# A change to a kernel

A Trainium2 kernel in raw Bass. Each change is traced through the code before it is run; then its result is given, and at the end why.

## The inputs

The reference program's inputs, by name, type and shape:

~~~text
dense_ctx: float32 [512, 16]
ids: int32 [512, 32]
tbl_0: float32 [125000, 16]
tbl_1: float32 [12500, 16]
tbl_2: float32 [125000, 16]
tbl_3: float32 [125000, 16]
tbl_4: float32 [125000, 16]
tbl_5: float32 [1250, 16]
tbl_6: float32 [1250, 16]
tbl_7: float32 [1250, 16]
tbl_8: float32 [1000, 16]
tbl_9: float32 [1000, 16]
tbl_10: float32 [1000, 16]
tbl_11: float32 [12500, 16]
tbl_12: float32 [1250, 16]
tbl_13: float32 [125000, 16]
tbl_14: float32 [1250, 16]
tbl_15: float32 [125000, 16]
tbl_16: float32 [1250, 16]
tbl_17: float32 [125000, 16]
tbl_18: float32 [125000, 16]
tbl_19: float32 [1000, 16]
tbl_20: float32 [1000, 16]
tbl_21: float32 [1250, 16]
tbl_22: float32 [12500, 16]
tbl_23: float32 [1000, 16]
tbl_24: float32 [12500, 16]
tbl_25: float32 [12500, 16]
tbl_26: float32 [1250, 16]
tbl_27: float32 [125000, 16]
tbl_28: float32 [12500, 16]
tbl_29: float32 [1000, 16]
tbl_30: float32 [12500, 16]
tbl_31: float32 [1250, 16]
W_top1: float32 [208, 512]
b_top1: float32 [512]
W_top2: float32 [512, 256]
b_top2: float32 [256]
W_top3: float32 [256, 1]
L0_rec_W0: float32 [32, 32, 64]
L0_rec_W1: float32 [32, 64, 64]
L0_rec_W2: float32 [32, 64, 64]
~~~

## The kernel

This version passes the check below. Parts that the changes do not touch are left out, as marked.

~~~python
from contextlib import ExitStack
import numpy as np
import concourse.bass as bass
from concourse import mybir
F32 = mybir.dt.float32
I32 = mybir.dt.int32
ALU = mybir.AluOpType
ACT = mybir.ActivationFunctionType
P = 128
M = 32
D = 16
# ... lines 12 to 18 stand in the diff
LC = 4
NL = NC // LC
RING = 5
L2_ORDER = [*range(NG - LC // GC, NG), *range(NG - LC // GC)]
DEFERRED = 5
N0 = 4
# ... lines 25 to 47 stand in the diff
        def psum(name, shape):
# ... lines 49 to 64 stand in the diff
        w1_sb = sb("w1_sb", [P, NC, K])
        w2_sb = sb("w2_sb", [P, NC, K])
        wt1_sb = sb("wt1_sb", [P, 2, H1])
        fold_sb = sb("fold_sb", [P, K])
        wt2_sb = sb("wt2_sb", [P, C1, H2])
# ... lines 70 to 76 stand in the diff
        h2 = sb("h2", [P, C2, P])
        y_sb = sb("y_sb", [P, NB])
        w0_bwd_sb = x2_sb[:, 0:(N0 + FG) * K].rearrange("p (c k) -> p c k", k=K)
        acc = [psum(f"acc{n}", [P, TILE]) for n in range(2)]
# ... lines 81 to 87 stand in the diff
        ident_in = sem("ident_in")
        w0_in = sem("w0_in")
        w0b_in = sem("w0b_in")
        w1_in = sem("w1_in")
        w2_in = sem("w2_in")
        mlp_in = sem("mlp_in")
        ones_set = sem("ones_set")
        rows_ready = sem("rows_ready")
        w0_sym = sem("w0_sym")
        gathered = [sem(f"gathered{q}") for q in range(2)]
        transposed = sem("transposed")
        x0_copied = sem("x0_copied")
        x0_stored = [sem(f"x0_stored{q}") for q in range(2)]
        rep_in = sem("rep_in")
        rep_copied = sem("rep_copied")
        far_in = sem("far_in")
        own_in = [[sem(f"own_in{q}_{g}") for g in range(NL - 1)] for q in range(2)]
        first_in = sem("first_in")
        shared_in = sem("shared_in")
        ring_ready = sem("ring_ready")
        ring_used = sem("ring_used")
        far_dve = sem("far_dve")
        far_pool = sem("far_pool")
        far_used = sem("far_used")
        p2_dve = sem("p2_dve")
        p2_pool = sem("p2_pool")
        p2_used = sem("p2_used")
        x1_ready = sem("x1_ready")
        x1_b_ready = sem("x1_b_ready")
        x2_ready = sem("x2_ready")
        x2_sb_ready = sem("x2_sb_ready")
        acc_read = sem("acc_read")
        z_step = sem("z_step")
        z_last = sem("z_last")
        z_added = [sem(f"z_added{l}") for l in range(NZ)]
        z_folded = sem("z_folded")
        mlp_in_ready = sem("mlp_in_ready")
        h1_mm = sem("h1_mm")
        h1_ready = sem("h1_ready")
        h2_mm = sem("h2_mm")
        h2_ready = sem("h2_ready")
        y_mm = sem("y_mm")
        y_ready = sem("y_ready")
        y_out = sem("y_out")
        def z2_ps(i):
# ... lines 133 to 155 stand in the diff
        def p2_pool_until(p, c):
            return sum(len(pool_chunks(n)) for n in range(p)) + pool_chunks(p).index(c) + 1
        PER_PAIR = NG + G0
        def layer1_turn(p, g):
            return G0 + PER_PAIR * p + g
        def layer0_turn(p, n):
            return PER_PAIR * p + n
# ... lines 163 to 176 stand in the diff
        def _(sp):
            def wait_stored(p):
                sp.wait_ge(x0_stored[p % 2], 32 * (p // 2 + 1))
# ... lines 180 to 198 stand in the diff
                    sp.wait_ge(p2_used, NL * (p - 1) + 1)
                load_shifts(p, LC * (NL - 1), LC, shared_in)
            sp.dma_start(ids_sb[:], ids).then_inc(ids_in, 16)
            sp.dma_start(base_sb[:], row_base).then_inc(base_in, 16)
            sp.dma_start(ident[:], eye).then_inc(ident_in, 16)
            sp.dma_start(w0_sb[:], w0_fwd).then_inc(w0_in, 16)
            sp.dma_start(w0_bwd_sb, w0_bwd).then_inc(w0b_in, 16)
            sp.dma_start(w1_sb[:], w1).then_inc(w1_in, 16)
            sp.dma_start(w2_sb[:], w2).then_inc(w2_in, 16)
            sp.dma_start(wt1_sb[:, 0, :], w_top1[0:2 * K, :]).then_inc(mlp_in, 16)
            sp.dma_start(wt1_sb[0:K + ND, 1, :], w_top1[2 * K:NZ * K + ND, :]).then_inc(mlp_in, 16)
            sp.dma_start(fold_sb[:], fold).then_inc(mlp_in, 16)
            sp.dma_start(wt2_sb[:], w_top2.rearrange("(c p) n -> p c n", p=P)).then_inc(mlp_in, 16)
            sp.dma_start(wt3_sb[:], w_top3).then_inc(mlp_in, 16)
            sp.dma_start(wt1_sb[K + ND:K + ND + 1, 1, :], b_top1).then_inc(mlp_in, 16)
            sp.dma_start(bt2_sb[:], b_top2).then_inc(mlp_in, 16)
            sp.wait_ge(ones_set, 1)
            sp.dma_start(mlp_in_2d[K:K + ND, :, :], dense_t.rearrange("n (i b) -> n i b", b=P)).then_inc(mlp_in, 16)
            wait_stored(0)
            load_rep(0)
            load_shifts(0, 0, GC, first_in)
            load_shifts(0, GC, GC, own_in[0][0])
            load_far(0)
            for g in range(1, NL - 1):
                load_own(0, g)
            load_shared(0)
            wait_stored(1)
            load_rep(1)
            load_far(1)
# ... lines 228 to 236 stand in the diff
                    for g in range(NL - 1):
# ... lines 238 to 244 stand in the diff
                    if p >= 2 and jj == 0:
# ... lines 246 to 362 stand in the diff
                act.wait_ge(z_folded, 2 * i + 1)
                if i:
                    act.wait_ge(h1_mm, i)
                nc.scalar.activation(mlp_in_01[:], aux[:, 0:P], ACT.Copy).then_inc(mlp_in_ready, 1)
            def copy_z2(i):
                act.wait_ge(z_folded, 2 * i + 2)
                nc.scalar.activation(mlp_in_2d[0:K, i, :], z2_ps(i), ACT.Copy).then_inc(mlp_in_ready, 1)
            def finish_h1(i):
                act.wait_ge(h1_mm, i + 1)
                if i:
                    act.wait_ge(h2_mm, i)
                nc.scalar.activation(h1[:], h1_ps(i).rearrange("p (c n) -> p c n", n=P), ACT.Relu).then_inc(h1_ready, 1)
            def finish_h2(i):
                act.wait_ge(h2_mm, i + 1)
                if i:
                    act.wait_ge(y_mm, i)
                for c in range(C2):
                    last = nc.scalar.activation(h2[:, c, :], aux[:, TILE + P * c:TILE + P * c + P], ACT.Relu,
                                                bias=bt2_sb[:, c:c + 1])
                last.then_inc(h2_ready, 1)
            def finish_y(i):
                act.wait_ge(y_mm, i + 1)
                nc.scalar.activation(y_sb[:, i:i + 1], y_ps, ACT.Copy).then_inc(y_ready, 1)
                act.wait_ge(y_ready, i + 1)
                act.dma_start(y[i * P:i * P + P, :], y_sb[:, i:i + 1]).then_inc(y_out, 16)
            copy_x0(0)
# ... lines 389 to 398 stand in the diff
                    act.wait_ge(mlp_in_ready, 2 * i)
                    if i >= 2:
                        act.wait_ge(y_ready, i - 1)
                if q == 1 and i:
# ... lines 403 to 421 stand in the diff
                layer2_done(p)
            copy_z01(NB - 1)
            copy_z2(NB - 1)
            finish_h1(NB - 1)
            finish_h2(NB - 1)
            finish_y(NB - 1)
# ... lines 428 to 435 stand in the diff
            def layer0(p):
                q = p % 2
                dve.wait_ge(rep_copied, p + 1)
                for n in range(G0):
                    if p == 0 and n == 0:
                        dve.wait_ge(first_in, 16)
                    else:
# ... lines 443 to 450 stand in the diff
                dve.wait_ge(x1_ready, p + 1)
                for g in range(NG):
                    if g * GC // LC == NL - 1:
                        dve.wait_ge(shared_in, 16 * (p + 1))
                    else:
# ... lines 456 to 574 stand in the diff
                g = L2_ORDER[n]
                for c in range(GC):
                    if GC * g + c in pool_chunks(p):
# ... lines 578 to 584 stand in the diff
            def fold_z01(i):
# ... lines 586 to 607 stand in the diff
                    nc.tensor.matmul(h1_ps(i)[:, P * c:P * c + P], wt1_sb[:, 0, P * c:P * c + P], mlp_in_01[:],
                                     start=(c == 0), stop=False, skip_group_check=True)
            def mlp_h1_2d(i):
                rows = K + ND + 1
                for c in range(C1):
                    last = nc.tensor.matmul(h1_ps(i)[:, P * c:P * c + P], wt1_sb[0:rows, 1, P * c:P * c + P],
                                            mlp_in_2d[0:rows, i, :], start=False, stop=True, skip_group_check=True)
                last.then_inc(h1_mm, 1)
            def mlp_h1(i):
                pe.wait_ge(mlp_in_ready, 2 * i + 2)
                mlp_h1_01(i)
                mlp_h1_2d(i)
            def mlp_h2(i):
                pe.wait_ge(h1_ready, i + 1)
                for c in range(C1):
                    for n in range(C2):
                        last = nc.tensor.matmul(aux[:, TILE + P * n:TILE + P * n + P], wt2_sb[:, c, P * n:P * n + P],
                                                h1[:, c, :], start=(c == 0 and n == 0), stop=(c == C1 - 1),
                                                skip_group_check=True)
                last.then_inc(h2_mm, 1)
            def mlp_y(i):
                pe.wait_ge(h2_ready, i + 1)
                for c in range(C2):
                    last = nc.tensor.matmul(y_ps, h2[:, c, :], wt3_sb[:, c:c + 1], start=(c == 0), stop=(c == C2 - 1))
# ... lines 632 to 673 stand in the diff
            fold_z01(NB - 1)
            keep_busy(4, acc[0])
            fold_last_z2()
            pe.wait_ge(mlp_in_ready, 2 * NB - 1)
            mlp_h1_01(NB - 1)
            pe.wait_ge(mlp_in_ready, 2 * NB)
            mlp_h1_2d(NB - 1)
            keep_busy(3, acc[0])
            mlp_h2(NB - 1)
            mlp_y(NB - 1)
def layer0_rows():
    part, chunk = np.meshgrid(np.arange(P), np.arange(N0 + FG), indexing="ij")
    near = chunk < N0
    a = np.where(near, part // 4 + 4 * (part % 4), part // FG) % M
    b = np.where(near, part // 4 + FIRST_SHIFT + chunk, part // FG + HALF) % M
    used = near | (part % FG == chunk - N0)
    return M * a + b, M * b + a, used, used & (a != b)
# ... lines 691 to 699 stand in the diff
    fwd, bwd, used_fwd, used_bwd = layer0_rows()
    w0 = np.asarray(inputs["L0_rec_W0"]).reshape(M * M, K)
# ... lines 702 to 713 stand in the diff
        "w1": pair_rows(np.asarray(inputs["L0_rec_W1"])),
        "w2": pair_rows(np.asarray(inputs["L0_rec_W2"])),
        "w_top1": np.ascontiguousarray(inputs["W_top1"]),
        "b_top1": np.ascontiguousarray(np.asarray(inputs["b_top1"]).reshape(1, -1)),
        "w_top2": np.ascontiguousarray(inputs["W_top2"]),
        "b_top2": np.ascontiguousarray(np.asarray(inputs["b_top2"]).reshape(-1, P).T),
        "w_top3": np.ascontiguousarray(np.asarray(inputs["W_top3"]).reshape(-1, P).T),
        "eye": np.eye(P, dtype=np.float32),
        "fold": np.tile(np.eye(K, dtype=np.float32), (2, 1)),
    }
    nc = bacc.Bacc("TRN2", target_bir_lowering=False, num_devices=1)
    ap = {n: nc.dram_tensor(n, a.shape, mybir.dt.from_np(a.dtype), kind="ExternalInput").ap()
          for n, a in arrays.items()}
    y = nc.dram_tensor("y", (ids.shape[0], 1), F32, kind="ExternalOutput").ap()
    build(nc, ap["fold"], ap["row_base"], ap["dense_t"], ap["ids"], ap["table"], ap["w0_fwd"], ap["w0_bwd"],
# ... lines 729 to 732 left out
~~~

## The check

Each version is built for the chip and then run in the instruction-level simulator with its race detector on. The run must end, and the outputs must be finite and agree with the reference within bounds. A version can fail by a data race, a semaphore race, a deadlock, NaN or inf, wrong values, a read of memory that it has not written, or a refusal by the build. The simulator fills memory that was never written with NaN and refuses most reads of bytes that still belong to an earlier tile. The race detector takes semaphore waits and drains, with what follows from them, as order. Queue order serves between TensorE's matmuls and transposes, except in the row-tile case below; on another engine it does not order a compute instruction's write after an earlier compute instruction's read, whatever the distance. It also counts as data races, when nothing orders them, two engines on one PSUM bank and 32-partition quadrant, reads included; two matmuls from different row tiles of one tiling mode into one bank and quadrant; and two Pool instructions in which different Q7 cores both read or both write the same 16 partitions, the cores being counted from each operand's start partition. A wait on an engine's compute instruction covers its earlier compute instructions. Most reads of SBUF or PSUM bytes last written under another tensor's name are refused, padding included.

## Change 1, to the kernel above

~~~diff
--- before.py
+++ after.py
@@ -12,7 +12,7 @@
 K = 64
 TILE = 512
 PAIR = 2 * TILE
-BS = PAIR // D
+UNITS = (32, 64, 64, 64, 64, 64, 64, 64, 32)
 NC = M * K // P
 GC = 2
 NG = NC // GC
@@ -25,23 +25,35 @@
 G0 = N0 // GC
 HALF = M // 2
 FG = P // HALF
-FC = PAIR // FG
+FC_MAX = PAIR // FG
 ROWS = M + HALF
 SLOT = ROWS * PAIR
-FJ = M // 2
+FJ_MAX = M // 2
+FJS = tuple(M * n // P for n in UNITS)
 H1 = 512
 H2 = 256
 FIRST_SHIFT = 12
 def slot_shift(i):
     return (FIRST_SHIFT + i) % NC
+def width(u):
+    return D * UNITS[u]
+def first_gather(u):
+    return sum(FJS[:u])
+def mlp_block(u):
+    if 1 <= u < len(UNITS) - 2:
+        return (u - 1) // 2, 64 * ((u - 1) % 2)
+    return len(UNITS) // 2 - 1, {0: 0, len(UNITS) - 2: 32, len(UNITS) - 1: 96}[u]
+def mlp_stage(u):
+    return ((u - 1) // 2, (u - 1) % 2) if u else (0, 0)
 def build(nc, fold, row_base, dense_t, ids, table, w0_fwd, w0_bwd, w1, w2, w_top1, b_top1, w_top2, b_top2, w_top3, eye, y):
-    NP = ids.shape[1]
-    NB = NP // 2
+    NU = len(UNITS)
+    NB = sum(UNITS) // P
+    NJ = sum(FJS)
     ND = dense_t.shape[0]
     C1 = H1 // P
     C2 = H2 // P
     NZ = 3
-    x0_dram = nc.dram_tensor("x0_scratch", (NP, ROWS, PAIR), F32, kind="Internal").ap()
+    x0_dram = nc.dram_tensor("x0_scratch", (NU, ROWS, PAIR), F32, kind="Internal").ap()
     with ExitStack() as ctx:
         def sb(name, shape, dt=F32):
             return ctx.enter_context(nc.sbuf_tensor(name, shape, dt))
@@ -49,16 +61,16 @@
             return ctx.enter_context(nc.psum_tensor(name, shape, F32))
         def sem(name):
             return ctx.enter_context(nc.semaphore(name))
-        ids_sb = sb("ids_sb", [P, NP, FJ], I32)
-        base_sb = sb("base_sb", [P, FJ], I32)
-        rows_sb = sb("rows_sb", [P, NP, FJ], I32)
-        gath = [sb(f"gath{q}", [P, FJ * D]) for q in range(2)]
+        ids_sb = sb("ids_sb", [P, NJ], I32)
+        base_sb = sb("base_sb", [P, FJS[0] + FJ_MAX], I32)
+        rows_sb = sb("rows_sb", [P, NJ], I32)
+        gath = [sb(f"gath{q}", [P, FJ_MAX * D]) for q in range(2)]
         ident = sb("ident", [P, P])
         x0_t = sb("x0_t", [P, 2 * P])
         x0rep = sb("x0rep", [P, PAIR])
-        x0far = sb("x0far", [P, 2, FC])
-        x0sh_own = [sb(f"x0sh_own{q}", [P, NC - LC, PAIR]) for q in range(2)]
-        x0sh_shared = sb("x0sh_shared", [P, LC, PAIR])
+        x0far = sb("x0far", [P, 2, FC_MAX])
+        x0sh_own = [sb(f"x0sh_own{q}", [P, (NC - LC) * PAIR]) for q in range(2)]
+        x0sh_shared = sb("x0sh_shared", [P, LC * PAIR])
         x2_sb = sb("x2_sb", [P, PAIR])
         ring = sb("ring", [P, RING, GC, PAIR])
         w0_sb = sb("w0_sb", [P, N0 + FG, K])
@@ -70,7 +82,7 @@
         wt3_sb = sb("wt3_sb", [P, C2])
         bt2_sb = sb("bt2_sb", [P, C2])
         relu_z = [sb(f"relu_z{l}", [P, TILE]) for l in range(NZ)]
-        z = [[sb(f"z{l}_{n}", [P, P]) for n in range(2)] for l in range(NZ)]
+        z = [[sb(f"z{l}_{n}", [P, P]) for n in range(3)] for l in range(NZ)]
         mlp_in_01 = sb("mlp_in_01", [2 * K, P])
         mlp_in_2d = sb("mlp_in_2d", [K + ND + 1, NB, P])
         h1 = sb("h1", [P, C1, P])
@@ -81,7 +93,6 @@
         x1_ps = psum("x1_ps", [P, PAIR])
         x2_ps = psum("x2_ps", [P, PAIR])
         aux = psum("aux", [P, PAIR])
-        x0_ps = aux[:, TILE + 2 * P:PAIR]
         y_ps = aux[:, TILE:TILE + 1]
         ids_in = sem("ids_in")
         base_in = sem("base_in")
@@ -133,23 +144,38 @@
             return aux[0:K, TILE:TILE + P] if i == NB - 1 else aux[0:K, P:2 * P]
         def h1_ps(i):
             return x2_ps[:, 0:TILE] if i == NB - 1 else aux[:, 0:TILE]
-        def x0_chunks(q, c, n):
+        def x0_ps(u):
+            return aux[:, TILE + 2 * P:TILE + 2 * P + FJS[u] * D]
+        def x0_chunks(u, c, n):
+            w = width(u)
             if c < NC - LC:
-                return x0sh_own[q][:, c:c + n, :]
-            return x0sh_shared[:, c - (NC - LC):c - (NC - LC) + n, :]
+                return x0sh_own[u % 2][:, c * w:(c + n) * w].rearrange("p (c w) -> p c w", w=w)
+            c -= NC - LC
+            return x0sh_shared[:, c * w:(c + n) * w].rearrange("p (c w) -> p c w", w=w)
+        def ring_slot(u, turn):
+            return ring[:, turn % RING, :, 0:width(u)]
+        def z_of(u, l):
+            i, at = mlp_block(u)
+            return z[l][z_buffer(i)][:, at:at + UNITS[u]]
+        def z_buffer(i):
+            return 2 if i == NB - 1 else i % 2
+        def units_until(i):
+            return NU if i == NB - 1 else 2 * i + 3
+        def gathered_until(u):
+            return 16 * sum(FJS[u % 2:u + 1:2])
         def pool_chunks(p):
-            return (2, 3, 8, 9, 11) if p >= NP - 2 else (2, 3, 8, 9)
+            return (2, 3, 8, 9, 11) if p >= NU - 3 else (2, 3, 8, 9)
         def dve_chunks(p):
-            if p == NP - 1:
+            if p == NU - 1:
                 return ((12, 1), (13, 1), (14, 2), (0, 2), (4, 2), (6, 2), (10, 1))
-            return ((0, 2), (4, 2), (6, 2), (10, 1 if p == NP - 2 else 2))
+            return ((0, 2), (4, 2), (6, 2), (10, 1 if p >= NU - 3 else 2))
         def late_dve_chunks(p):
-            return dve_chunks(p)[2:] if p == NP - 2 else ()
+            return dve_chunks(p)[2:] if p == NU - 2 else ()
         def dve_steps(p):
-            return len(dve_chunks(p)) + (0 if p == NP - 1 else 2)
+            return len(dve_chunks(p)) + (0 if p == NU - 1 else 2)
         def p2_dve_until(p, c):
             done = sum(dve_steps(n) for n in range(p))
-            if c >= NC - LC and p < NP - 1:
+            if c >= NC - LC and p < NU - 1:
                 return done + 2
             late = [n for n, (first, count) in enumerate(dve_chunks(p)) if first <= c < first + count]
             return done + dve_steps(p) - len(dve_chunks(p)) + late[0] + 1
@@ -163,14 +189,14 @@
         def unit(p, layer):
             if p == 0 and layer == 0:
                 return 0
-            if p >= NP - 2 and layer:
-                return {(NP - 2, 1): 3 * NP - 5, (NP - 1, 1): 3 * NP - 3, (NP - 2, 2): 3 * NP - 2, (NP - 1, 2): 3 * NP - 1}[p, layer]
+            if p >= NU - 2 and layer:
+                return {(NU - 2, 1): 3 * NU - 5, (NU - 1, 1): 3 * NU - 3, (NU - 2, 2): 3 * NU - 2, (NU - 1, 2): 3 * NU - 1}[p, layer]
             return 3 * p + (-1, 1, 3)[layer]
         def bank(p, layer):
-            if p == NP - 1 and layer == 2:
+            if p == NU - 1 and layer == 2:
                 return x1_ps[:, 0:TILE]
-            if p >= NP - 2 and layer:
-                return acc[layer - 1] if p == NP - 2 and layer == 2 else acc[(NP - 1 - p) % 2]
+            if p >= NU - 2 and layer:
+                return acc[layer - 1] if p == NU - 2 and layer == 2 else acc[(NU - 1 - p) % 2]
             return acc[unit(p, layer) % 2]
         block = ctx.enter_context(nc.Block())
         @block.sync
@@ -180,19 +206,22 @@
             def load_rep(p):
                 if p >= 1:
                     sp.wait_ge(rep_copied, p)
-                src = bass.AP(x0_dram.tensor, p * SLOT, [[PAIR, M], [4 * PAIR, 4], [1, PAIR]])
-                sp.dma_start(x0rep[:], src).then_inc(rep_in, 16)
+                w = width(p)
+                src = bass.AP(x0_dram.tensor, p * SLOT, [[w, M], [4 * w, 4], [1, w]])
+                sp.dma_start(x0rep[:, 0:w], src).then_inc(rep_in, 16)
             def load_far(p):
                 if p >= 1:
                     sp.wait_ge(far_used, p)
-                src = bass.AP(x0_dram.tensor, p * SLOT, [[FC, P], [HALF * PAIR, 2], [1, FC]])
-                sp.dma_start(x0far[:], src).then_inc(far_in, 16)
+                w = width(p)
+                src = bass.AP(x0_dram.tensor, p * SLOT, [[w // FG, P], [HALF * w, 2], [1, w // FG]])
+                sp.dma_start(x0far[:, :, 0:w // FG], src).then_inc(far_in, 16)
             def load_shifts(p, c, n, then):
-                src = bass.AP(x0_dram.tensor, p * SLOT + slot_shift(c) * PAIR, [[PAIR, M], [0, 4], [1, n * PAIR]])
-                sp.dma_start(x0_chunks(p % 2, c, n), src).then_inc(then, 16)
+                w = width(p)
+                src = bass.AP(x0_dram.tensor, p * SLOT + slot_shift(c) * w, [[w, M], [0, 4], [1, n * w]])
+                sp.dma_start(x0_chunks(p, c, n), src).then_inc(then, 16)
             def load_own(p, g):
                 if p >= 2:
-                    sp.wait_ge(p2_used, NL * (p - 2) + g + 2)
+                    sp.wait_ge(p2_used, NL * (p - 2) + (min(2 * g + 3, NL) if p == 2 else g + 2))
                 load_shifts(p, LC * g, LC, own_in[p % 2][g])
             def load_shared(p):
                 if p >= 1:
@@ -228,9 +257,9 @@
             load_own(1, 0)
             for g in range(1, NL - 1):
                 load_own(1, g)
-            for p in range(NP - 1):
+            for p in range(NU - 1):
                 load_shared(p + 1)
-                if p + 2 < NP:
+                if p + 2 < NU:
                     wait_stored(p + 2)
                     load_rep(p + 2)
                     load_far(p + 2)
@@ -238,7 +267,7 @@
                         load_own(p + 2, g)
         @block.gpsimd
         def _(pool):
-            ahead = [(p, jj) for p in range(NP) for jj in range(FJ)]
+            ahead = [(p, jj) for p in range(NU) for jj in range(FJS[p])]
             steps = [0]
             def gather(n):
                 for p, jj in ahead[:n]:
@@ -246,117 +275,121 @@
                         pool.wait_ge(transposed, p - 1)
                     pool.indirect_dma_start(
                         out=gath[p % 2][:, D * jj:D * jj + D], out_offset=None, in_=table,
-                        in_offset=bass.IndirectOffsetOnAxis(ap=rows_sb[:, p, jj:jj + 1], axis=0),
+                        in_offset=bass.IndirectOffsetOnAxis(ap=rows_sb[:, first_gather(p) + jj:first_gather(p) + jj + 1],
+                                                            axis=0),
                     ).then_inc(gathered[p % 2], 16)
                 del ahead[:n]
             def add(out, a, b, then):
                 nc.gpsimd.tensor_tensor(out, a, b, ALU.add).then_inc(then, 1)
             def sum_z(p, l):
-                r = relu_z[l]
+                r, s = relu_z[l], UNITS[p]
                 pool.wait_ge(acc_read, unit(p, l) + 1)
-                for n in (256, 128):
+                for n in (4 * s, 2 * s):
                     add(r[:, 0:n], r[:, 0:n], r[:, n:2 * n], z_step)
                     steps[0] += 1
                     pool.wait_ge(z_step, steps[0])
-                i, q = divmod(p, 2)
-                if i >= 2 and q == 0:
-                    pool.wait_ge(z_folded, 2 * (i - 1))
-                add(z[l][i % 2][:, BS * q:BS * q + BS], r[:, 0:BS], r[:, BS:2 * BS], z_added[l])
+                if mlp_block(p) == (2, 0):
+                    pool.wait_ge(z_folded, 2)
+                add(z_of(p, l), r[:, 0:s], r[:, s:2 * s], z_added[l])
             def far_products(p):
                 pool.wait_ge(far_in, 16 * (p + 1))
-                nc.gpsimd.tensor_tensor(x0far[:, 0, :], x0far[:, 0, :], x0far[:, 1, :], ALU.mult).then_inc(far_pool, 1)
+                n = width(p) // FG
+                nc.gpsimd.tensor_tensor(x0far[:, 0, 0:n], x0far[:, 0, 0:n], x0far[:, 1, 0:n],
+                                        ALU.mult).then_inc(far_pool, 1)
             def layer2(p):
                 pool.wait_ge(x2_sb_ready, p + 1)
                 for c in pool_chunks(p):
-                    chunk = x0_chunks(p % 2, c, 1)[:, 0, :]
-                    nc.gpsimd.tensor_tensor(chunk, chunk, x2_sb[:], ALU.mult).then_inc(p2_pool, 1)
+                    chunk = x0_chunks(p, c, 1)[:, 0, :]
+                    nc.gpsimd.tensor_tensor(chunk, chunk, x2_sb[:, 0:width(p)], ALU.mult).then_inc(p2_pool, 1)
             pool.wait_ge(rows_ready, 1)
-            gather(FJ)
-            pool.wait_ge(transposed, 1)
-            gather(4)
-            pool.wait_ge(x0_stored[0], 32)
-            gather(4)
-            pool.wait_ge(rep_in, 16)
-            gather(8)
-            for p in range(NP):
-                more = 4 if p == 0 else 3
+            gather(FJS[0])
+            pool.wait_ge(rows_ready, 2)
+            gather(FJS[1])
+            for p in range(NU):
+                step = {0: 2, 2: 4}.get(p, 3)
                 pool.wait_ge(ring_ready, layer1_turn(p, 0) + 1)
                 if p == 0:
                     sum_z(0, 0)
-                gather(more)
+                gather(step)
                 pool.wait_ge(ring_ready, layer1_turn(p, 2) + 1)
-                if 1 <= p < NP - 1:
+                if 1 <= p < NU - 1:
                     sum_z(p - 1, 2)
-                gather(more)
+                gather(step)
                 pool.wait_ge(ring_ready, layer1_turn(p, 4) + 1)
-                gather(more)
+                gather(step)
                 pool.wait_ge(ring_ready, layer1_turn(p, 6) + 1)
-                gather(more)
-                if p + 1 < NP:
+                if 1 <= p < NU - 1:
                     far_products(p + 1)
+                gather(step)
+                if p == 0:
+                    far_products(1)
                 layer2(p)
-                if p == NP - 1:
+                if p == NU - 1:
                     break
                 sum_z(p, 1)
-                if p + 1 < NP:
-                    sum_z(p + 1, 0)
-                gather(4)
+                if p == 0:
+                    gather(8)
+                sum_z(p + 1, 0)
+                if p:
+                    gather(4)
         @block.scalar
         def _(act):
-            def spread_tile(src, x, t):
+            def spread_tile(p, src, x, t):
+                n = width(p) // 2
                 for half in range(2):
-                    last = nc.scalar.activation(x[64 * half:64 * half + 64, TILE * t:TILE * t + TILE],
-                                                src[64 * t:64 * t + 64, :], ACT.Relu)
+                    last = nc.scalar.activation(x[64 * half:64 * half + 64, n * t:n * t + n],
+                                                src[64 * t:64 * t + 64, 0:n], ACT.Relu)
                 return last
-            def spread(src, x, ready):
-                spread_tile(src, x, 0)
-                spread_tile(src, x, 1).then_inc(ready, 1)
-            def keep_z(src, l):
-                nc.scalar.activation(relu_z[l][:], src[:], ACT.Relu).then_inc(acc_read, 1)
+            def spread(p, src, x, ready):
+                spread_tile(p, src, x, 0)
+                spread_tile(p, src, x, 1).then_inc(ready, 1)
+            def keep_z(p, src, l):
+                n = width(p) // 2
+                nc.scalar.activation(relu_z[l][:, 0:n], src[:, 0:n], ACT.Relu).then_inc(acc_read, 1)
             def layer0_done(p):
                 act.wait_ge(ring_used, layer0_turn(p, G0 - 1) + 1)
                 act.wait_ge(far_used, p + 1)
                 if p:
                     act.wait_ge(ring_ready, layer1_turn(p - 1, NG - 1) + 1)
                 if p:
-                    spread(bank(p, 0), x1_ps, x1_ready)
+                    spread(p, bank(p, 0), x1_ps, x1_ready)
                     act.wait_ge(z_added[0], p)
                 else:
-                    spread_tile(bank(0, 0), x1_ps, 0).then_inc(x1_ready, 1)
+                    spread_tile(0, bank(0, 0), x1_ps, 0).then_inc(x1_ready, 1)
                     act.wait_ge(x1_b_ready, 1)
-                keep_z(bank(p, 0), 0)
+                keep_z(p, bank(p, 0), 0)
             def layer1_done(p):
                 act.wait_ge(ring_used, layer1_turn(p, NG - 1) + 1)
                 if p:
                     act.wait_ge(p2_dve, sum(dve_steps(n) for n in range(p)) - len(late_dve_chunks(p - 1)))
                 for t in range(2):
-                    spread_tile(bank(p, 1), x2_ps, t).then_inc(x2_ready, 1)
+                    spread_tile(p, bank(p, 1), x2_ps, t).then_inc(x2_ready, 1)
                 if p:
                     act.wait_ge(p2_pool, sum(len(pool_chunks(n)) for n in range(p)))
                     act.wait_ge(p2_dve, sum(dve_steps(n) for n in range(p)))
-                spread(bank(p, 1), x2_sb, x2_sb_ready)
+                spread(p, bank(p, 1), x2_sb, x2_sb_ready)
                 if p:
                     act.wait_ge(z_added[1], p)
-                keep_z(bank(p, 1), 1)
+                keep_z(p, bank(p, 1), 1)
             def layer2_done(p):
                 act.wait_ge(p2_used, NL * (p + 1))
                 if p:
                     act.wait_ge(z_added[2], p)
-                keep_z(bank(p, 2), 2)
+                keep_z(p, bank(p, 2), 2)
             def copy_x0(p):
                 act.wait_ge(transposed, p + 1)
                 if p:
                     act.wait_ge(x0_stored[(p - 1) % 2], 32 * ((p - 1) // 2 + 1))
-                nc.scalar.activation(x0_t[:], x0_ps, ACT.Copy).then_inc(x0_copied, 1)
+                q, base, s, w = p % 2, p * SLOT, UNITS[p], width(p)
+                nc.scalar.activation(x0_t[:, 0:4 * s], x0_ps(p), ACT.Copy).then_inc(x0_copied, 1)
                 act.wait_ge(x0_copied, p + 1)
-                q, base = p % 2, p * SLOT
-                whole = bass.AP(x0_dram.tensor, base, [[BS, P], [8 * PAIR, 4], [1, BS]])
-                act.dma_start(whole, x0_t[:].rearrange("p (g b) -> p g b", b=BS)).then_inc(x0_stored[q], 16)
-                wrap = bass.AP(x0_dram.tensor, base + M * PAIR, [[BS, P], [8 * PAIR, 2], [1, BS]])
-                act.dma_start(wrap, x0_t[:, 0:P].rearrange("p (g b) -> p g b", b=BS)).then_inc(x0_stored[q], 16)
+                whole = bass.AP(x0_dram.tensor, base, [[s, P], [8 * w, 4], [1, s]])
+                act.dma_start(whole, x0_t[:, 0:4 * s].rearrange("p (g b) -> p g b", b=s)).then_inc(x0_stored[q], 16)
+                wrap = bass.AP(x0_dram.tensor, base + M * w, [[s, P], [8 * w, 2], [1, s]])
+                act.dma_start(wrap, x0_t[:, 0:2 * s].rearrange("p (g b) -> p g b", b=s)).then_inc(x0_stored[q], 16)
             def copy_rep(p):
                 act.wait_ge(rep_in, 16 * (p + 1))
-                for t in range(2):
+                for t in range(width(p) // TILE):
                     last = nc.scalar.activation(aux[:, TILE * t:TILE * t + TILE], x0rep[:, TILE * t:TILE * t + TILE], ACT.Copy)
                 last.then_inc(rep_copied, 1)
             def copy_z01(i):
@@ -389,10 +422,10 @@
             copy_rep(0)
             layer0_done(0)
             act.wait_ge(mlp_in, 8 * 16)
-            for p in range(NP):
-                i, q = divmod(p, 2)
-                if p == 0:
-                    copy_x0(1)
+            for p in range(NU):
+                i, q = mlp_stage(p)
+                if p < 3:
+                    copy_x0(p + 1)
                 if q == 0 and i:
                     copy_z01(i - 1)
                     copy_z2(i - 1)
@@ -403,19 +436,19 @@
                     finish_h2(i - 1)
                     act.wait_ge(h2_ready, i)
                     act.wait_ge(h1_ready, i)
-                if p + 1 < NP:
+                if p + 1 < NU:
                     act.wait_ge(x0_copied, p + 2)
                     copy_rep(p + 1)
                 layer1_done(p)
-                if p + 1 < NP:
+                if p + 1 < NU:
                     layer0_done(p + 1)
-                if p + 2 < NP:
+                if 4 <= p + 2 < NU:
                     copy_x0(p + 2)
                 if q == 0 and i:
                     finish_h1(i - 1)
-                if p == NP - 2:
+                if p == NU - 2:
                     continue
-                if p == NP - 1:
+                if p == NU - 1:
                     layer2_done(p - 1)
                 if q == 1 and i:
                     finish_y(i - 1)
@@ -428,8 +461,8 @@
             act.wait_ge(y_out, 16 * NB)
         @block.vector
         def _(dve):
-            x1_bc = x1_ps[:].unsqueeze(1).broadcast_to([P, GC, PAIR])
-            x2_bc = [x2_ps[:].unsqueeze(1).broadcast_to([P, n, PAIR]) for n in (1, 2)]
+            def spread_over(x, p, n):
+                return x[:, 0:width(p)].unsqueeze(1).broadcast_to([P, n, width(p)])
             def free_turn(turn):
                 if turn >= RING:
                     dve.wait_ge(ring_used, turn + 1 - RING)
@@ -443,8 +476,7 @@
                         dve.wait_ge(own_in[q][0], 16 * (p // 2 + 1))
                     turn = layer0_turn(p, n)
                     free_turn(turn)
-                    nc.vector.tensor_tensor(ring[:, turn % RING, :, :], x0_chunks(q, GC * n, GC),
-                                            aux[:].unsqueeze(1).broadcast_to([P, GC, PAIR]),
+                    nc.vector.tensor_tensor(ring_slot(p, turn), x0_chunks(p, GC * n, GC), spread_over(aux, p, GC),
                                             ALU.mult).then_inc(ring_ready, 1)
             def layer1(p):
                 q = p % 2
@@ -456,119 +488,128 @@
                         dve.wait_ge(own_in[q][g * GC // LC], 16 * (p // 2 + 1))
                     turn = layer1_turn(p, g)
                     free_turn(turn)
-                    nc.vector.tensor_tensor(ring[:, turn % RING, :, :], x0_chunks(q, GC * g, GC), x1_bc,
+                    nc.vector.tensor_tensor(ring_slot(p, turn), x0_chunks(p, GC * g, GC), spread_over(x1_ps, p, GC),
                                             ALU.mult).then_inc(ring_ready, 1)
             def layer2(p):
                 for t in range(2):
                     dve.wait_ge(x2_ready, 2 * p + t + 1)
-                    if p == NP - 1:
+                    if p == NU - 1:
                         continue
-                    half = x0sh_shared[:, :, TILE * t:TILE * t + TILE]
-                    x2_half = x2_ps[:, TILE * t:TILE * t + TILE].unsqueeze(1).broadcast_to([P, LC, TILE])
+                    w = width(p) // 2
+                    half = x0_chunks(p, NC - LC, LC)[:, :, w * t:w * t + w]
+                    x2_half = x2_ps[:, w * t:w * t + w].unsqueeze(1).broadcast_to([P, LC, w])
                     nc.vector.tensor_tensor(half, half, x2_half, ALU.mult).then_inc(p2_dve, 1)
                 for c, n in dve_chunks(p):
                     if (c, n) in late_dve_chunks(p):
                         continue
-                    chunk = x0_chunks(p % 2, c, n)
-                    nc.vector.tensor_tensor(chunk, chunk, x2_bc[n - 1], ALU.mult).then_inc(p2_dve, 1)
+                    chunk = x0_chunks(p, c, n)
+                    nc.vector.tensor_tensor(chunk, chunk, spread_over(x2_ps, p, n), ALU.mult).then_inc(p2_dve, 1)
             def layer2_late(p):
                 dve.wait_ge(x2_sb_ready, p + 1)
                 for c, n in late_dve_chunks(p):
-                    chunk = x0_chunks(p % 2, c, n)
-                    nc.vector.tensor_tensor(chunk, chunk, x2_sb[:].unsqueeze(1).broadcast_to([P, n, PAIR]),
-                                            ALU.mult).then_inc(p2_dve, 1)
+                    chunk = x0_chunks(p, c, n)
+                    nc.vector.tensor_tensor(chunk, chunk, spread_over(x2_sb, p, n), ALU.mult).then_inc(p2_dve, 1)
             def sum_z(p, l, no):
-                r = relu_z[l]
+                r, s = relu_z[l], UNITS[p]
                 dve.wait_ge(acc_read, unit(p, l) + 1)
-                nc.vector.tensor_tensor(r[:, 0:256], r[:, 0:256], r[:, 256:512], ALU.add).then_inc(z_last, 1)
+                nc.vector.tensor_tensor(r[:, 0:4 * s], r[:, 0:4 * s], r[:, 4 * s:8 * s], ALU.add).then_inc(z_last, 1)
                 dve.wait_ge(z_last, 2 * no + 1)
-                nc.vector.tensor_tensor(r[:, 0:128], r[:, 0:128], r[:, 128:256], ALU.add).then_inc(z_last, 1)
+                nc.vector.tensor_tensor(r[:, 0:2 * s], r[:, 0:2 * s], r[:, 2 * s:4 * s], ALU.add).then_inc(z_last, 1)
                 dve.wait_ge(z_last, 2 * no + 2)
-                q = p % 2
-                nc.vector.tensor_tensor(z[l][p // 2 % 2][:, BS * q:BS * q + BS], r[:, 0:BS], r[:, BS:P],
-                                        ALU.add).then_inc(z_added[l], 1)
+                nc.vector.tensor_tensor(z_of(p, l), r[:, 0:s], r[:, s:2 * s], ALU.add).then_inc(z_added[l], 1)
             nc.vector.memset(mlp_in_2d[K:K + ND + 1, :, :], 1.0).then_inc(ones_set, 1)
             dve.wait_ge(ids_in, 16)
             dve.wait_ge(base_in, 16)
-            nc.vector.tensor_tensor(rows_sb[:], ids_sb[:], base_sb[:].unsqueeze(1).broadcast_to([P, NP, FJ]),
+            small = FJS[0]
+            nc.vector.tensor_tensor(rows_sb[:, 0:small], ids_sb[:, 0:small], base_sb[:, 0:small],
+                                    ALU.add).then_inc(rows_ready, 1)
+            nc.vector.tensor_tensor(rows_sb[:, NJ - small:NJ], ids_sb[:, NJ - small:NJ], base_sb[:, 0:small], ALU.add)
+            nc.vector.tensor_tensor(rows_sb[:, small:NJ - small].rearrange("p (n j) -> p n j", j=FJ_MAX),
+                                    ids_sb[:, small:NJ - small].rearrange("p (n j) -> p n j", j=FJ_MAX),
+                                    base_sb[:, small:].unsqueeze(1).broadcast_to([P, NU - 2, FJ_MAX]),
                                     ALU.add).then_inc(rows_ready, 1)
             dve.wait_ge(w0_in, 16)
             dve.wait_ge(w0b_in, 16)
             nc.vector.tensor_tensor(w0_sb[:], w0_sb[:], w0_bwd_sb, ALU.add).then_inc(w0_sym, 1)
             layer0(0)
             dve.wait_ge(far_in, 16)
-            nc.vector.tensor_tensor(x0far[:, 0, :], x0far[:, 0, :], x0far[:, 1, :], ALU.mult).then_inc(far_dve, 1)
+            n = width(0) // FG
+            nc.vector.tensor_tensor(x0far[:, 0, 0:n], x0far[:, 0, 0:n], x0far[:, 1, 0:n], ALU.mult).then_inc(far_dve, 1)
             dve.wait_ge(far_used, 1)
+            w = width(0) // 2
             for half in range(2):
-                last = nc.vector.tensor_scalar(x1_ps[64 * half:64 * half + 64, TILE:PAIR], bank(0, 0)[64:128, :],
+                last = nc.vector.tensor_scalar(x1_ps[64 * half:64 * half + 64, w:2 * w], bank(0, 0)[64:128, 0:w],
                                                0.0, None, ALU.max)
             last.then_inc(x1_b_ready, 1)
             dve.wait_ge(x1_b_ready, 1)
-            for p in range(NP):
+            for p in range(NU):
                 layer1(p)
-                if p + 1 < NP:
+                if p + 1 < NU:
                     layer0(p + 1)
                 else:
                     layer2_late(p - 1)
                 layer2(p)
-            sum_z(NP - 2, 2, 0)
-            sum_z(NP - 1, 1, 1)
+            sum_z(NU - 2, 2, 0)
+            sum_z(NU - 1, 1, 1)
         @block.tensor
         def _(pe):
-            def both(to, w, prod, start, stop):
+            def both(to, w, prod, n, start, stop):
                 for t in range(2):
-                    last = nc.tensor.matmul(to[64 * t:64 * t + 64, :], w, prod[:, TILE * t:TILE * t + TILE],
+                    last = nc.tensor.matmul(to[64 * t:64 * t + 64, 0:n], w, prod[:, n * t:n * t + n],
                                             start=start, stop=stop)
                 return last
             def keep_busy(n, to):
                 for _ in range(n):
                     nc.tensor.matmul(to[:, 0:P], ident[:], ident[:], start=True, stop=True)
             def transpose_x0(p):
-                pe.wait_ge(gathered[p % 2], 16 * FJ * (p // 2 + 1))
+                pe.wait_ge(gathered[p % 2], gathered_until(p))
                 if p:
                     pe.wait_ge(x0_copied, p)
-                i = p // 2 - 2
-                if i >= 0 and p % 2 == 0:
+                    pe.wait_ge(ring_ready, layer0_turn(p - 1, G0 - 1) + 1)
+                stage, second = mlp_stage(p)
+                i = stage - 2
+                if i >= 1 and not second:
                     pe.wait_ge(y_ready, i)
-                if i >= 0 and p % 2:
+                if i >= 0 and second:
                     pe.wait_ge(h2_ready, i + 1)
-                for jh in range(2):
+                for jh in range(FJS[p] // 8):
                     for t in range(2):
-                        last = nc.tensor.matmul(x0_ps[64 * t:64 * t + 64, P * jh:P * jh + P],
+                        last = nc.tensor.matmul(x0_ps(p)[64 * t:64 * t + 64, P * jh:P * jh + P],
                                                 gath[p % 2][:, P * jh + 64 * t:P * jh + 64 * t + 64], ident[:],
                                                 start=True, stop=True)
                 last.then_inc(transposed, 1)
             def begin_unit(p, layer):
-                if p == NP - 1 and layer == 2:
+                if p == NU - 1 and layer == 2:
                     pe.wait_ge(ring_ready, layer1_turn(p, NG - 1) + 1)
-                elif p == NP - 1 and layer == 1:
+                elif p == NU - 1 and layer == 1:
                     pe.wait_ge(acc_read, unit(p, 0) + 1)
                 elif unit(p, layer) >= 2:
                     pe.wait_ge(acc_read, unit(p, 1) + 1 if layer == 2 else unit(p, layer) - 1)
             def layer0(p):
-                to = bank(p, 0)
+                to, w = bank(p, 0), width(p) // 2
                 begin_unit(p, 0)
                 for n in range(G0):
                     turn = layer0_turn(p, n)
                     pe.wait_ge(ring_ready, turn + 1)
                     for c in range(GC):
-                        done = both(to, w0_sb[:, GC * n + c, :], ring[:, turn % RING, c, :], n == 0 and c == 0, False)
+                        done = both(to, w0_sb[:, GC * n + c, :], ring_slot(p, turn)[:, c, :], w, n == 0 and c == 0, False)
                     done.then_inc(ring_used, 1)
                 if p == 0:
                     pe.wait_ge(far_dve, 1)
                 else:
                     pe.wait_ge(far_pool, p)
+                f = width(p) // FG
                 for c in range(FG // 2):
                     for t in range(2):
-                        done = nc.tensor.matmul(to[64 * t:64 * t + 64, FC * c:FC * c + FC],
-                                                w0_sb[:, N0 + FG // 2 * t + c, :], x0far[:, 0, :],
+                        done = nc.tensor.matmul(to[64 * t:64 * t + 64, f * c:f * c + f],
+                                                w0_sb[:, N0 + FG // 2 * t + c, :], x0far[:, 0, 0:f],
                                                 start=False, stop=(c == FG // 2 - 1))
                 done.then_inc(far_used, 1)
             def layer1_group(p, g):
                 turn = layer1_turn(p, g)
                 pe.wait_ge(ring_ready, turn + 1)
                 for c in range(GC):
-                    done = both(bank(p, 1), w1_sb[:, GC * g + c, :], ring[:, turn % RING, c, :],
+                    done = both(bank(p, 1), w1_sb[:, GC * g + c, :], ring_slot(p, turn)[:, c, :], width(p) // 2,
                                 g == 0 and c == 0, g == NG - 1 and c == GC - 1)
                 done.then_inc(ring_used, 1)
             def layer2_group(p, n):
@@ -578,7 +619,7 @@
                         pe.wait_ge(p2_pool, p2_pool_until(p, GC * g + c))
                     else:
                         pe.wait_ge(p2_dve, p2_dve_until(p, GC * g + c))
-                    done = both(bank(p, 2), w2_sb[:, GC * g + c, :], x0_chunks(p % 2, GC * g + c, 1)[:, 0, :],
+                    done = both(bank(p, 2), w2_sb[:, GC * g + c, :], x0_chunks(p, GC * g + c, 1)[:, 0, :], width(p) // 2,
                                 n == 0 and c == 0, n == NG - 1 and c == GC - 1)
                 if (n + 1) * GC % LC == 0:
                     done.then_inc(p2_used, 1)
@@ -586,22 +627,22 @@
                 if i:
                     pe.wait_ge(h1_ready, i)
                 for l in range(2):
-                    pe.wait_ge(z_added[l], 2 * (i + 1))
-                    last = nc.tensor.matmul(aux[K * l:K * l + K, 0:P], fold_sb[:], z[l][i % 2][:], start=True, stop=True)
+                    pe.wait_ge(z_added[l], units_until(i))
+                    last = nc.tensor.matmul(aux[K * l:K * l + K, 0:P], fold_sb[:], z[l][z_buffer(i)][:], start=True, stop=True)
                 last.then_inc(z_folded, 1)
             def fold_z2(i):
-                pe.wait_ge(z_added[2], 2 * (i + 1))
+                pe.wait_ge(z_added[2], units_until(i))
                 pe.wait_ge(mlp_in_ready, 2 * i + 1)
-                nc.tensor.matmul(z2_ps(i), fold_sb[:], z[2][i % 2][:], start=True, stop=True).then_inc(z_folded, 1)
+                nc.tensor.matmul(z2_ps(i), fold_sb[:], z[2][z_buffer(i)][:], start=True, stop=True).then_inc(z_folded, 1)
             def fold_last_z2():
-                pe.wait_ge(z_added[2], NP - 1)
+                pe.wait_ge(z_added[2], NU - 1)
                 pe.wait_ge(y_ready, NB - 1)
-                to = z2_ps(NB - 1)
-                nc.tensor.matmul(to[:, 0:BS], fold_sb[:], z[2][(NB - 1) % 2][:, 0:BS], start=True, stop=True)
-                pe.wait_ge(acc_read, unit(NP - 1, 2) + 1)
-                for d in range(TILE // BS):
-                    last = nc.tensor.matmul(to[:, BS:P], fold_sb[:], relu_z[2][:, BS * d:BS * d + BS],
-                                            start=(d == 0), stop=(d == TILE // BS - 1))
+                to, s = z2_ps(NB - 1), UNITS[NU - 1]
+                nc.tensor.matmul(to[:, 0:P - s], fold_sb[:], z[2][z_buffer(NB - 1)][:, 0:P - s], start=True, stop=True)
+                pe.wait_ge(acc_read, unit(NU - 1, 2) + 1)
+                for d in range(D // 2):
+                    last = nc.tensor.matmul(to[:, P - s:P], fold_sb[:], relu_z[2][:, s * d:s * d + s],
+                                            start=(d == 0), stop=(d == D // 2 - 1))
                 last.then_inc(z_folded, 1)
             def mlp_h1_01(i):
                 for c in range(C1):
@@ -632,42 +673,41 @@
                 last.then_inc(y_mm, 1)
             pe.wait_ge(ident_in, 16)
             transpose_x0(0)
-            keep_busy(48, acc[1])
+            keep_busy(32, acc[1])
             pe.wait_ge(w0_sym, 1)
             layer0(0)
             pe.wait_ge(w1_in, 16)
             pe.wait_ge(w2_in, 16)
             pe.wait_ge(mlp_in, 8 * 16)
-            for p in range(NP):
-                i, q = divmod(p, 2)
+            for p in range(NU):
+                i, q = mlp_stage(p)
                 begin_unit(p, 1)
                 for g in range(NG):
                     if q == 0 and i and g == 2:
                         fold_z01(i - 1)
                     if q == 0 and i and g == 4:
                         fold_z2(i - 1)
-                    if p == 0 and g == 1:
-                        transpose_x0(1)
+                    if p < 3 and g == (5, 4, 1)[p]:
+                        transpose_x0(p + 1)
                     if q == 1 and i and g == 2:
-                        pe.wait_ge(x0_copied, min(p + 2, NP))
+                        pe.wait_ge(x0_copied, min(p + 2, NU))
                         mlp_h2(i - 1)
                     layer1_group(p, g)
-                if p + 1 < NP:
+                if p + 1 < NU:
                     layer0(p + 1)
-                if p == NP - 1:
+                if p == NU - 1:
                     for n in range(DEFERRED, NG):
                         layer2_group(p - 1, n)
                 begin_unit(p, 2)
-                for n in range(DEFERRED if p == NP - 2 else NG):
-                    if n == 1 and p + 2 < NP:
-                        pe.wait_ge(ring_ready, layer0_turn(p + 1, G0 - 1) + 1)
+                for n in range(DEFERRED if p == NU - 2 else NG):
+                    if 4 <= p + 2 < NU and n == (5 if p == 2 else 1):
                         transpose_x0(p + 2)
                     if n == 3 and q == 0 and i:
                         pe.wait_ge(ring_ready, layer0_turn(p + 1, G0 - 1) + 1)
                         mlp_h1(i - 1)
                     if n == 4 and q == 1 and i:
-                        pe.wait_ge(x0_copied, min(p + 3, NP))
-                        if p + 1 < NP:
+                        pe.wait_ge(x0_copied, min(p + 3, NU))
+                        if p + 1 < NU:
                             pe.wait_ge(ring_ready, layer0_turn(p + 1, G0 - 1) + 1)
                         mlp_y(i - 1)
                     layer2_group(p, n)
@@ -691,9 +731,13 @@
 def pair_rows(w):
     part, i = np.meshgrid(np.arange(P), np.arange(NC), indexing="ij")
     return np.ascontiguousarray(w[(part // 4 + slot_shift(i)) % M, part % K])
-def field_order():
-    f2, jj = np.meshgrid(np.arange(2), np.arange(FJ), indexing="ij")
-    return 16 * (jj // 8) + 8 * f2 + jj % 8
+def gather_places(u):
+    n = UNITS[u]
+    part, jj = np.meshgrid(np.arange(P), np.arange(FJS[u]), indexing="ij")
+    i, at = mlp_block(u)
+    sample = P * i + at + part % n
+    field = (P // n) * 8 * (jj // 8) + 8 * (part // n) + jj % 8
+    return sample, field
 def kernel(**inputs):
     import concourse.bacc as bacc
     from concourse.bass_utils import run_bass_kernel_spmd
@@ -702,12 +746,12 @@
     ids = np.asarray(inputs["ids"])
     tables = [np.asarray(inputs[f"tbl_{f}"]) for f in range(M)]
     first_row = np.cumsum([0] + [t.shape[0] for t in tables])[:M].astype(np.int32)
-    fields = field_order()
+    places = [gather_places(u) for u in range(len(UNITS))]
     zero = np.zeros((), np.float32)
     arrays = {
         "dense_t": np.ascontiguousarray(np.asarray(inputs["dense_ctx"]).T),
-        "ids": np.ascontiguousarray(ids.reshape(-1, BS, M)[:, :, fields].transpose(2, 1, 0, 3).reshape(P, -1, FJ)),
-        "row_base": np.ascontiguousarray(np.repeat(first_row[fields], BS, axis=0)),
+        "ids": np.ascontiguousarray(np.concatenate([ids[sample, field] for sample, field in places], axis=1)),
+        "row_base": np.ascontiguousarray(np.concatenate([first_row[field] for _, field in places[:2]], axis=1)),
         "table": np.concatenate(tables, axis=0),
         "w0_fwd": np.ascontiguousarray(np.where(used_fwd[:, :, None], w0[fwd], zero)),
         "w0_bwd": np.ascontiguousarray(np.where(used_bwd[:, :, None], w0[bwd], zero)),
~~~

### Trace

1. The hunks in order.
   - Constants: `UNITS` replaces `BS`, with `FJS`, `width`, `mlp_block` and `mlp_stage`. `x0_scratch` takes `NU` slots.
   - SBUF: `ids_sb`, `base_sb` and `rows_sb` are reshaped, `x0sh_*` is flattened, and `z` gets three buffers.
   - PSUM: `x0_ps` becomes a function. `ring_slot`, `z_of` and `gathered_until` are added.
   - SP: loads are sized by `width(p)`, and `load_own` gets a new count for `p == 2`.
   - Pool: the gather schedule, `sum_z` and `far_products` change.
   - ACT: `spread_tile`, `keep_z`, `copy_x0` and `copy_rep` are sized per unit, with `copy_x0(p + 1)` for `p < 3`.
   - DVE: row sums are split, operands are sized per unit, and the first unit's second `x1_ps` half is written at `w:2 * w`.
   - PE: matmul widths, transpose places, folds and waits change.
   - Host: `gather_places` is added.

2. Numbers. NU=9, NB=4, and FJS=(8,16×7,8), so NJ=128. `width` is 512 for units 0 and 8, else 1024. FG=8, NG=8, NL=4. Blocks: units 1..6 fill blocks 0,1,2 at 0 and 64. Unit 0 goes to (3,0), unit 7 to (3,32) and unit 8 to (3,96). The four spans 0-31, 32-95 and 96-127 tile block 3 exactly.

3. Does the host order match the scratch layout? For n=32 the field is 8*(part//32)+jj, covering 0..31. For n=64 it is 16*(jj//8)+8*(part//64)+jj%8. After the transpose, row (jj%8)*16+d goes to address q*s, and `w` = 16*s, so `[[s, P], [8 * w, 4], [1, s]]` puts group g at fields 8g. The two agree.

4. Gather counts. Before the loop: 24. Pool p=0 adds 8+8, giving 40 (units 0-2). p=1 adds 16, giving 56. p=2 adds 16+4, giving 76. p=3 reaches 92, p=4 108, p=5 124 and p=6 128. `gathered_until(1)`=256, `(2)`=384 and `(4)`=640, each all increments of that parity so far. Unit 3 is complete at the end of pool p=1, ahead of the PE's p=2, g=1 transpose. Unit 4 is complete before `layer2(2)`, ahead of n=5. No count falls short.

5. Can the new transpose places deadlock? `transpose_x0(1)` at p=0, g=5 needs `x0_copied` 1 and `ring_ready` 2, both earlier. ACT p=0 waits for `transposed` 2, and PE groups 0..4 need only DVE's layer 1 products and no further ACT work. `transpose_x0(2)` at p=1, g=4 needs unit 2's rows, the last 8 gathers of which are issued by pool after `sum_z(0, 1)`, which needs ACT's `keep_z` of p=0. That is already past. SP's `load_shared(1)` needs `p2_used` 1, raised at n=1 of PE p=0. No cycle shows.

6. Buffer reuse across widths. Unit 2's own group g covers columns 4096g..4096g+4095, which in unit 0 (chunk of 512) are groups 2g and 2g+1. Unit 0 own group j is released at `p2_used` j+2, so 2g+3 is required: g=0 gives 3, g=1 gives min(5,4)=4, and g=2 gives 4. Unit 8 over unit 6 waits for group g while touching group g//2, which is conservative.

7. `z` buffers. Block 2 reuses buffer 0; unit 5 is (2,0) and waits `z_folded` 2, after both folds of block 0. `fold_z01(0)` waits for 3, namely units 0,1,2. Block 3 uses buffer 2, with waits of 9, and `fold_last_z2` waits for 8 and reads columns 0..95, written by units 0 and 7. The tail uses 8 slices of 32 out of the 256 columns of `relu_z[2]`. Sound.

8. The `aux` bank 1. `transpose_x0(p)` waits for `ring_ready` of `layer0(p - 1)`, so DVE's reads are finished. Transpose 6 waits `h2_ready` 1, transpose 7 `y_ready` 1 and transpose 8 `h2_ready` 2. `mlp_h2` and `mlp_y` wait for `x0_copied`. Those pairs are ordered.

9. SBUF: about 205.7 thousand bytes per partition by addition, against about 213.0 thousand usable (208 KiB). The space holds, with more than 5 KiB to spare.

10. The first unit's `x1_ps`. ACT: `act.wait_ge(ring_used, layer0_turn(p, G0 - 1) + 1)`, which is 2, then `far_used` 1, then `spread_tile(0, bank(0, 0), x1_ps, 0).then_inc(x1_ready, 1)`. With n=256 and t=0 it writes `x1_ps` partitions 0-63 and 64-127, columns 0:256. DVE: `dve.wait_ge(far_used, 1)`, w=256, then `x1_ps[64 * half:64 * half + 64, w:2 * w]`, which is columns 256:512 on the same partitions.

11. Are these in one bank? A bank is 2 KiB, 512 fp32. `x1_ps` is `[P, PAIR]`, two banks, and columns 0..511 are its first. Before the change DVE wrote `TILE:PAIR`, the second bank, while ACT wrote the first. Now both write the first bank, in all four quadrants.

12. Does anything order the two writers? The ACT path waits on `ring_used` and `far_used` only before its write, and waits for `x1_b_ready` only after it. DVE waits for `far_used` 1 and reads `x1_ready` only later, in `layer1(0)`. Both are released by the same PE increment, and neither waits for the other. The columns are disjoint, but the Trainium skill's PSUM page says that two engines in one bank × quadrant collide whatever the address, and the check counts this as a data race. The finding stands on every schedule.

13. The sources of those reads: ACT reads `bank(0, 0)` partitions 0-63 (`src[64 * t:...]`, t=0) and DVE reads 64:128. These are different quadrants, so they do not conflict. ACT's `keep_z` waits for `x1_b_ready`, so it is ordered.

14. Other units with width 512: `spread(p, bank(8, 0), x1_ps, x1_ready)` is done wholly by ACT. `layer1_done` writes the `x2_ps` halves one at a time, incrementing `x2_ready` after each. For p=0, w=256, both halves lie in one bank. After the first half raises `x2_ready` 1, DVE `layer2(0)` reads `x2_ps[:, 0:256]` while ACT writes columns 256:512 of the same bank. This is a second unordered pair of the same kind, met later than step 10. For p=8 DVE skips with `continue`, so it does not arise.

15. Weighing. Counts, layouts, reuse and deadlock all close. Two PSUM bank conflicts remain, both from narrowing unit 0 so that its two halves share a bank. The first met is ACT against DVE on the first bank of `x1_ps` just after `far_used` reaches 1. The forecast is a data race reported there.

Verdict before the run: it fails with a data race (chance of passing: 3 in 100).

### Result

The version failed with a data race.

~~~text
PsumBankConflict: PSUM bank conflict (core 0): Activation WRITE(x1_ps) and the earlier DVE WRITE(x1_ps) both use PSUM bank 2, partitions 0-31, and nothing orders them: the earlier instruction is DVE instruction #9 and engine Activation is only synchronized with DVE instructions through #8.
Prior Instruction I-1226 : DVE TensorScalarPtr wait:S[far_used]>=1 out=[dt.float32@x1_ps_set+256:[[1024, 64], [1, 256]]] in=[dt.float32@acc0_set+32768:[[512, 64], [1, 256]], 0] op0=AluOpType.max reverse0=False op1=AluOpType.bypass reverse1=False apply_transpose=False is_tensor_scalar_addr=False is_scalar_tensor_tensor=False is_tensor_tensor_scan=False negate_second_output=False 
Current Instruction I-830 : ACT Activation wait:S[far_used]>=1 out=[dt.float32@x1_ps_set:[[1024, 64], [1, 256]]] in=[dt.float32@acc0_set:[[512, 64], [1, 256]], 0, 1, 0] func=ActivationFunctionType.Relu 
~~~

## Trying a fix

Step 10 found this pair: DVE's `TensorScalarPtr` into `x1_ps` columns 256:512 and ACT's `Activation` into 0:256, in bank 2, both released only by `far_used` 1. DVE must also wait for `x1_ready` 1. Step 14's `x2_ps` pair needs count 2 when a unit's halves share a bank.

~~~diff
--- before.py
+++ after.py
@@ -493,5 +493,5 @@
             def layer2(p):
                 for t in range(2):
-                    dve.wait_ge(x2_ready, 2 * p + t + 1)
+                    dve.wait_ge(x2_ready, 2 * p + (t + 1 if width(p) > TILE else 2))
                     if p == NU - 1:
                         continue
@@ -537,4 +537,5 @@
             nc.vector.tensor_tensor(x0far[:, 0, 0:n], x0far[:, 0, 0:n], x0far[:, 1, 0:n], ALU.mult).then_inc(far_dve, 1)
             dve.wait_ge(far_used, 1)
+            dve.wait_ge(x1_ready, 1)
             w = width(0) // 2
             for half in range(2):
~~~

ACT raises `x1_ready` before it waits for `x1_b_ready`, so DVE's added wait closes no cycle and orders the two writes. In `layer1_done(0)` ACT raises `x2_ready` twice with no wait between, so waiting for 2 cannot block either, and DVE then reads a finished bank. Wider units keep their counts and no storage is added. The remaining risk is a third fault hidden behind these, in the new transpose and fold order; recounting it showed none. Chance of passing: 87 in 100.

The patched version failed with a data race.

~~~text
PsumBankConflict: PSUM bank conflict (core 0): Activation READ(acc1) and the earlier PE WRITE(acc1) both use PSUM bank 1, partitions 0-31, and nothing orders them: the earlier instruction is PE instruction #689 and engine Activation is only synchronized with PE instructions through #682. Two engines may not access one 2048-byte PSUM bank within the same 32-partition quadrant at the same time, reads included and whether or not their bytes overlap (here partitions 0-63 on PE and 0-127 on Activation): the bank is one single-ported RAM per partition and the hardware does not arbitrate. On trn2 the NEFF runs to completion and NRT reports TRAINIUM_NC_ERROR_TYPE_PSUM_COLLISION (NRT_EXEC_COMPLETED_WITH_ERR, code 1004), a colliding read can return corrupted data and a colliding Activation or DVE write is mostly dropped; measured for every pairing of a PE write, an Activation read or write and a DVE read or write in one block, clean across quadrants and across banks. Order the two with a semaphore wait, or put them on different banks. (neuron-cc's scheduler fences such pairs, in a pass concour
~~~

### A second try, on top of the first

The first fault is gone, and another that it hid now shows. Counting the printed `matmul` calls, PE #682 ends p=6 and #689 is the third matmul of `layer1_group(7, 1)`, in `bank(7, 1)`: `acc[(NU - 1 - 7) % 2]`, that is `acc[1]`. ACT's read over partitions 0-127 fits `keep_z(6, bank(6, 2), 2)`: unit 21, also `acc[1]`. `begin_unit(7, 1)` waits only for `acc_read` 21, which covers unit 20, `(7, 0)`, in `acc[0]`. The fixed tail choice suited an even number of units, and the change made `NU` 9. `(7, 2)` in `acc[1]` has the same slip: its wait covers `(7, 1)`, while `(8, 0)` occupies `acc[1]`. Each tail unit kept in `acc` belongs in the bank of its own p's layer 0, which the printed waits guard; a longer wait would leave that second clash.

~~~diff
--- before.py
+++ after.py
@@ -197,5 +197,5 @@
                 return x1_ps[:, 0:TILE]
             if p >= NU - 2 and layer:
-                return acc[layer - 1] if p == NU - 2 and layer == 2 else acc[(NU - 1 - p) % 2]
+                return acc[unit(p, 0) % 2]
             return acc[unit(p, layer) % 2]
         block = ctx.enter_context(nc.Block())
~~~

`(7, 0)`, `(7, 1)` and `(7, 2)` now use `acc[0]`, `(8, 0)` and `(8, 1)` use `acc[1]`. The waits are for `acc_read` 21, 23, 22 and 24 in front of `(7, 1)`, `(7, 2)`, `(8, 0)` and `(8, 1)`, each covering the bank's last reader. No wait is added, so no cycle is. The closing `keep_busy` on `acc[0]` follows `z_added[1]` 9, which DVE raises after seeing `acc_read` 26. A third fault in the tail remains possible. Chance of passing: 88 in 100.

The patched version passed the check.

The pass confirms the three edits together; it was not run on a chip, and no run tested the `x2_ps` hunk alone. The patch cures the faults. It gives up the overlap of the paired writes to `x1_ps` and, in unit 0, of DVE's first layer 2 product with ACT's second `x2_ps` half. ACT could instead wait for `x1_b_ready` before its write.

## Why change 1 failed

The rule is in the check and the Trainium skill's PSUM page: two engines must not use one bank and quadrant together, even at disjoint columns. In the earlier kernel the first pair was equally unordered, but DVE's `TILE:PAIR` was the second bank.

The accumulators follow the same rule in time: before a matmul writes a bank, PE must be ordered after the last read of that bank, here mostly by the `acc_read` wait. A wait for the reads up to the unit before last suffices only while consecutive unit numbers alternate between the two banks. The earlier tail lines kept that alternation up to `(NP - 1, 0)` because `NP` was even; `(NP - 1, 1)` shared a bank with `(NP - 1, 0)` under a longer wait of its own.

A chip would likely be harmed too: the page measured ScalarE and VectorE writes colliding, with writes mostly dropped, and one increment releases both streams here. Not run on a chip.

The trace in hindsight. The forecast was right. Steps 10 to 12 decided it.

Step 15 is false in "Counts, layouts, reuse and deadlock all close. Two PSUM bank conflicts remain": accumulator reuse does not close. With `NU` = 9, unit numbers 21 (6, layer 2), 22 (7, layer 1) and 23 (8, layer 0) all land in `acc[1]`. The first try's run showed the clash of 21 and 22. The same slip stands one unit on: `begin_unit(8, 0)` waits for `acc_read` 22, where reading 22 needs 23. The patched version puts number 22 in `acc[0]`, which removes both. Step 2 is false in "The four spans": it lists three, and three tile block 3; the verdict does not turn on it.

Step 14's second conflict, on `x2_ps`, is sound on paper, and the patched version removes it too. No run reported it or the clash of 22 and 23.

To carry over. When a tile that two engines write or read in halves becomes narrower, recompute the PSUM bank of each half. When a unit count changes parity, recheck which accumulator consecutive units get against the `acc_read` waits.
